# A change to a kernel

A Trainium2 kernel in raw Bass. Each change is traced through the code before it is run; then its result is given, and at the end why.

## The inputs

From the reference program:

~~~python
kernel_name = 'mk_adaln_ffn_d4_seqx_r4_18e123'
~~~

The reference program's inputs, by name, type and shape:

~~~text
x: float32 [8, 512, 256]
cond_1024: float32 [8, 256]
L0_cond_Wz: float32 [512, 256]
L0_cond_bz: float32 [256]
L0_cond_Wr: float32 [512, 256]
L0_cond_br: float32 [256]
L0_cond_Wh: float32 [512, 256]
L0_cond_bh: float32 [256]
L0_cond_Wp: float32 [256, 256]
L0_cond_bp: float32 [256]
L0_ffn_gate_w: float32 [256, 8]
L0_ffn_gate_b: float32 [8]
L0_ffn_w1: float32 [8, 256, 1024]
L0_ffn_b1: float32 [8, 1024]
L0_ffn_w2: float32 [8, 1024, 256]
L0_ffn_b2: float32 [8, 256]
L1_cond_router_W: float32 [512, 8]
L1_cond_router_bias: float32 [8]
L1_cond_w1: float32 [256, 512]
L1_cond_w3: float32 [256, 512]
L1_cond_w2: float32 [512, 256]
L1_cond_W1e: float32 [8, 256, 256]
L1_cond_W2e: float32 [8, 256, 256]
L1_ffn_w1: float32 [8, 256, 128]
L1_ffn_b1: float32 [8, 128]
L1_ffn_w2: float32 [8, 128, 256]
L1_ffn_b2: float32 [8, 256]
L1_ffn_centroids: float32 [8, 256]
L1_ffn_w_route: float32 [8, 256]
L2_cond_conv_b: float32 [256]
L2_cond_Wp: float32 [256, 128]
L2_cond_bp: float32 [128]
L2_cond_Ws: float32 [256, 64]
L2_cond_bs: float32 [64]
L2_cond_A_log: float32 [64]
L2_cond_dt_log: float32 [64]
L2_cond_Wo: float32 [64, 256]
L2_cond_bo: float32 [256]
L2_ffn_wf: float32 [256, 256]
L2_ffn_uf: float32 [256, 256]
L2_ffn_bf: float32 [256]
L2_ffn_wi: float32 [256, 256]
L2_ffn_ui: float32 [256, 256]
L2_ffn_bi: float32 [256]
L2_ffn_wc: float32 [256, 256]
L2_ffn_uc: float32 [256, 256]
L2_ffn_bc: float32 [256]
L2_ffn_wo: float32 [256, 256]
L2_ffn_uo: float32 [256, 256]
L2_ffn_bo: float32 [256]
L2_ffn_in_c: float32 [256]
L3_cond_weight: float32 [256, 256]
L3_ffn_w_router: float32 [256]
L3_ffn_W1: float32 [256, 1024]
L3_ffn_b1: float32 [1024]
L3_ffn_W2: float32 [1024, 256]
L3_ffn_b2: float32 [256]
~~~

## The kernel

This version passes the check below. Parts that the changes do not touch are left out, as marked.

~~~python
from contextlib import ExitStack
import numpy as np
import concourse.bass as bass
from concourse import mybir
F32 = mybir.dt.float32
F16 = mybir.dt.float16
U32 = mybir.dt.uint32
ALU = mybir.AluOpType
ACT = mybir.ActivationFunctionType
AX_X = mybir.AxisListType.X
P = 128
B, T, D = 8, 512, 256
KD = D // P
NTOK = B * T
STEPS = 16
TURNS = T // STEPS
CHUNK = 4
HSCALE = 256.0
WSCALE = 256.0
GSCALE = HSCALE * WSCALE
E = 8
RING = 4
TILE = 512
NTILE = NTOK // TILE
NSUB = TILE // P
# ... lines 26 to 29 left out
NBLK = NTOK // P
# ... lines 31 to 33 left out
NMAX = NTOK // ET
SIDE = (NET - NET // 2, NET // 2)
MW = 16
RW = MW + D
# ... lines 38 to 40 left out
GRING = 4
TOPK3 = T // 2
NS = 64
def build_program(nc, t, out):
    ctx = ExitStack()
    with ctx:
        def sb(name, shape, dt=F32):
            return ctx.enter_context(nc.sbuf_tensor(name, shape, dt))
        def sem(name):
            return ctx.enter_context(nc.semaphore(name))
        XT = sb("XT", [P, KD, NTOK])
        HT = sb("HT", [P, KD, NTOK])
        WA = sb("WA", [P, 8192])
        WB = sb("WB", [P, 11264])
        GB = sb("GB", [P, 8192])
        ident = sb("ident", [P, P])
        ones = sb("ones", [P, P])
        RL = 17
        row_ops = sb("row_ops", [RL, 4 * D])
# ... lines 60 to 66 stand in the diff
        part_row = sb("part_row", [2, 2])
        hid = sb("hid", [P, RING, TILE])
        hidf = hid[:].rearrange("p r c -> p (r c)")
# ... lines 70 to 75 left out
        XW = 2 * ES * RW
# ... lines 77 to 82 left out
        row_out0 = GB[:, 5120:5120 + GRING * 2 * RW].rearrange("p (n c d) -> p n c d", n=GRING, c=2)
        row_out1 = GB[:, 2816:2816 + 2 * NSUB * 2 * RW].rearrange("p (n s c d) -> p n s c d", n=2, s=NSUB, c=2)
        ZW = E * 2 * RW
        zeros = WA[:, 0:ZW]
# ... lines 87 to 89 left out
        bias_unit = WA[0:2, ZW + 3072:ZW + 3072 + STEPS * B // 2].bitcast(F16)
        strict = sb("strict", [P, P])
        gk = sb("gk", [P, 2, NBLK])
        slots = sb("slots", [P, 2, NBLK], U32)
# ... lines 94 to 187 left out
        beats = GB[:, 1536:2560].bitcast(F16).rearrange("p (s c) -> p s c", s=NSUB)
        ties = GB[:, 2560:2816].bitcast(F16).rearrange("p (s c) -> p s c", s=NSUB)
        first_row = GB[:, 2816:2820]
        rank = GB[:, 2820:2824]
        pick = GB[:, 2824:2828]
        xrow3 = WA[:, 0:1024].rearrange("p (n s d) -> p n s d", n=2, s=ES)
        hrow = WA[:, 5120:6144].rearrange("p (n d) -> p n d", n=GRING)
        b3_row = WA[:, 3648:3904]
        back = GB[:].rearrange("p (b d) -> p b d", d=D)
# ... lines 197 to 199 left out
        gdram = nc.dram_tensor("gates", [NTILE, E, TILE], F32, kind="Internal").ap()
        unscale = sb("unscale", [P, STEPS // 2, KD, B])
        hist = GB[:, 8192 - STEPS * 2 * KD * B:8192].rearrange("p (s j) -> p s j", s=STEPS)
# ... lines 203 to 211 left out
        gate_z = sb("gate_z", [P, KD * B])
        keep = sb("keep", [P, KD * B])
        mix_times = sb("mix_times", [P, 2 * KD * B])
# ... lines 215 to 226 stand in the diff
        rh_part, rh_full = sem("rh_part"), sem("rh_full")
        h_part, h_full = sem("h_part"), sem("h_full")
        e_part, e_full = sem("e_part"), sem("e_full")
        keep_ready, mix_ready = sem("keep_ready"), sem("mix_ready")
        hist_copied = sem("hist_copied")
        vc, ac = sem("vector_link"), sem("scalar_link")
        prefer_ready = sem("prefer_ready")
# ... lines 234 to 243 left out
        moved = [sem(f"rows_moved{i}") for i in range(GRING)]
# ... lines 245 to 284 left out
        MOVED = 32 * NBLK // GRING
        SENT = NSUB * 2 * 16
        ROWS3 = 2 * NET
        BLK3 = 2 * NBLK
        TURNED3 = NBLK + 2 * NTILE
# ... lines 290 to 292 left out
        def cols(j, n=TILE):
            return bass.ds(j * TILE, n)
        def cols_of(b):
            return bass.ds(b * P, P)
        class Link:
            def __init__(self, eng, link_sem):
                self.eng, self.sem, self.n = eng, link_sem, 0
            def __call__(self, ins):
# ... lines 301 to 326 stand in the diff
                one = bass.ds(e, 1)
                sp.dma_start(w0_up[i], t["L0_ffn_w1"].rearrange("e (k p) f -> p e k f", p=P)[:, one]).then_inc(w0_loaded[i], 16)
# ... lines 329 to 345 left out
            for i, (name, n) in enumerate((("L2_cond_A_log", NS), ("L2_cond_dt_log", NS), ("L2_cond_bp", 2 * NS), ("L2_cond_bs", NS))):
                column(small_all[0:n, i:i + 1], col(name, 0, n)).then_inc(w2s_loaded, 16)
            for g, name in enumerate(("bf", "bi", "bc", "bo")):
# ... lines 349 to 352 left out
            sp.wait_ge(prefer_ready, 2 * E + 7)
            for dst, name in ((wsh1, "w1"), (wsh3, "w3"), (wsh2, "w2")):
                sp.dma_start(dst, t["L1_cond_" + name].rearrange("(k p) f -> p k f", p=P)).then_inc(w1_loaded, 16)
            for l in range(2):
                chunks = xg[l][0:E * CAP].rearrange("(e c p n) d -> c p e (n d)", e=E, p=P, n=2)
                for c in range(NMAX):
                    sp.dma_start(chunks[c], zeros.rearrange("p (e q) -> p e q", e=E)).then_inc(xg_zeroed[l], 16)
                sp.dma_start(xg[l][E * CAP:].rearrange("(p n) d -> p (n d)", p=P), zeros[:, 0:2 * RW]).then_inc(xg_zeroed[l], 16)
            for c in range(2):
                sp.dma_start(picked_out.rearrange("(c p n) d -> c p (n d)", c=2, p=P)[c], zeros[:, 0:NTOK // 2 * D // P]).then_inc(xg_zeroed[1], 16)
            def load_rows(l, i, n):
                at = sp.value_load(etab[0:1, 1, bass.ds(n, 1)], min_val=0, max_val=E * NMAX)
                sp.dma_start(xrow[:, i], xg[l].rearrange("(n s p) d -> p n s d", p=P, s=ES)[:, bass.ds(at, 1)]).then_inc(xrow_loaded[i], 16)
# ... lines 366 to 444 left out
            def store_batch(j):
                sp.wait_ge(out_rows, j + 1)
                for k in range(KD):
                    sp.dma_start(orows[:, j, k], HT[:, k, j * TILE:(j + 1) * TILE]).then_inc(stored, 16)
            for j in range(B):
                for q in range(GRING):
# ... lines 451 to 456 left out
            for j in range(B - 4, B):
                store_batch(j)
# ... lines 459 to 466 stand in the diff
            nc.gpsimd.iota(dest_row[:], [[P, NBLK], [NTOK, 2]], base=YFIRST, channel_multiplier=1,
                           allow_small_or_imprecise_dtypes=True).then_inc(const_ready, 1)
            nc.gpsimd.iota(dest_turn[:], [[STEPS, NBLK], [NTOK, 2]], base=YFIRST, channel_multiplier=0,
                           allow_small_or_imprecise_dtypes=True).then_inc(const_ready, 1)
            nc.gpsimd.iota(dest_first[:], [[-B, 1 + STEPS]], base=B, channel_multiplier=1,
                           allow_small_or_imprecise_dtypes=True).then_inc(const_ready, 1)
            nc.gpsimd.iota(pad_row[:], [[ET, NET], [P, ES]], base=0, channel_multiplier=1,
                           allow_small_or_imprecise_dtypes=True).then_inc(const_ready, 1)
            nc.gpsimd.iota(tile_no[:], [[1, NET]], base=0, channel_multiplier=0,
# ... lines 476 to 485 stand in the diff
                nc.gpsimd.memset(region[:, e:e + 1], float(e * CAP)).then_inc(prefer_ready, 1)
            nc.gpsimd.memset(unscale[:], 1.0 / HSCALE).then_inc(prefer_ready, 1)
# ... lines 488 to 503 stand in the diff
                pool.wait_ge(row_ready, b + 1)
                for c in range(2):
                    nc.gpsimd.indirect_dma_start(xg[0], bass.IndirectOffsetOnAxis(ap=slots[:, c, b:b + 1], axis=0),
                                                 row_out0[:, q, c], None).then_inc(moved[q], 16)
            def history(it, half):
                n = STEPS // 2
                made = hist[:, half * n:(half + 1) * n].rearrange("p s (k b two) -> p s k b two", k=KD, two=2)[:, :, :, :, 1]
                if it >= 2:
                    pool.wait_ge(row_psum, it - 1)
# ... lines 513 to 520 stand in the diff
                    pool.wait_ge(xg_zeroed[0], ZEROED[0])
                    for b in range(GRING - 1):
                        scatter_block(b)
                if it > GRING:
                    scatter_block(it - 2)
                for half in range(2):
                    history(it, half)
            for b in range(TURNS - 2, NBLK):
                scatter_block(b)
            def store_tile(l, n, x):
# ... lines 531 to 534 left out
                for s in range(ES):
                    nc.gpsimd.indirect_dma_start(yg, bass.IndirectOffsetOnAxis(ap=y_dest[:, x, s:s + 1], axis=0),
# ... lines 537 to 542 left out
            for j in range(NTILE):
                pool.wait_ge(slots_ready, NBLK + j + 1)
                for s in range(NSUB):
                    pool.wait_ge(row_ready, NBLK + j * NSUB + s + 1)
                    for c in range(2):
                        nc.gpsimd.indirect_dma_start(xg[1], bass.IndirectOffsetOnAxis(ap=slots1[:, j % 2, s, c:c + 1], axis=0),
# ... lines 549 to 551 left out
            nc.gpsimd.memset(ssm_y1[NS:NS + 1], 1.0).then_inc(prefer_ready, 1)
            pool.sem_inc(o2_added, 4)
            with pool.Fori(0, NTILE // 2) as j2:
                for i in range(2):
                    for m in range(KD):
                        n = j2 * 4 + i * 2 + m
                        pool.wait_ge(o2_tanh, n + 1)
                        x_t = XT[:, m, cols(j2 * 2 + i)]
                        nc.gpsimd.tensor_tensor(x_t, x_t, y2[:, i, m], ALU.add).then_inc(o2_added, 1)
            pool.wait_ge(o2_added, 2 * B + 4)
            for b in range(NBLK):
                pool.wait_ge(ranked, b // NSUB + 1)
                pool.wait_ge(row_ready, BLK3 + b // 2 + 1)
                nc.gpsimd.indirect_dma_start(picked_rows, bass.IndirectOffsetOnAxis(ap=slots[:, 0, b:b + 1], axis=0),
                                             hrow[:, b % GRING], None).then_inc(moved[b % GRING], 16)
            picked = picked_out.rearrange("(b n s p) d -> p b n s d", b=B, s=ES, p=P)
            for j in range(B):
# ... lines 569 to 571 left out
                for b in range(j * NSUB, (j + 1) * NSUB):
                    nc.gpsimd.indirect_dma_start(back[:, b], None, picked_out,
                                                 bass.IndirectOffsetOnAxis(ap=slots[:, 0, b:b + 1], axis=0)
# ... lines 575 to 585 stand in the diff
                return x[:].rearrange("p (k b) -> p k b", k=KD)
            def both(x):
                return x.rearrange("p (a d) -> p a d", a=1).to_broadcast([P, 2, D])
            def block_rows(b, bank):
                q = b % GRING
                act.wait_ge(row_psum, b + 1)
                if b >= GRING:
                    act.wait_ge(moved[q], 32 * (b // GRING))
                nc.scalar.copy(row_out0[:, q, :, MW:], both(bank)).then_inc(row_ready, 1)
# ... lines 595 to 600 stand in the diff
                    act.wait_ge(r_psum, n)
                    nc.scalar.activation(flat(gate_r), gate_in(r_bank, s), ACT.Tanh, scale=0.5 / GSCALE).then_inc(r_ready, 1)
                    act.wait_ge(z_psum, n)
# ... lines 604 to 609 stand in the diff
                        block_gate(it - 1)
                    if (s + 1) % CHUNK == 0:
                        q = s // CHUNK
                        act.wait_ge(p_psum, it * (STEPS // CHUNK) + q + 1)
                        pin = p_bank[:, 0:KD * (STEPS // CHUNK) * B].rearrange("p (m c) -> p m c", m=KD)
                        nc.scalar.activation(flat(entry), pin[:, :, q * B:(q + 1) * B], ACT.Tanh, scale=1.0 / GSCALE).then_inc(p_ready, 1)
            for it in range(TURNS):
                gru_turn(it, *banks[it % 2 * 4:it % 2 * 4 + 4])
            block_rows(NBLK - 1, banks[1][:, 0:D])
            block_gate(NBLK - 1)
            link = Link(act, ac)
            def hidden(S, n, count, func, bias, done):
                act.wait_ge(S["up_psum"], count + 1)
                act.wait_ge(S["hid_used"], count + 1)
                nc.scalar.activation(hid[:, n], banks[n][:], func, bias=bias).then_inc(S[done], 1)
# ... lines 625 to 627 left out
            act.sem_inc(ffn[0]["hid_ready"], RING)
            S = ffn[0]
            def hidden_tile(i, n2):
                act.wait_ge(w0_loaded[i], n2 * 64 + 64)
                for f in range(F0):
# ... lines 633 to 635 left out
                    nc.scalar.activation(hid0[:, f], banks[f % RING][:, 0:ET], ACT.Gelu, bias=b0_up[:, i, f:f + 1]
# ... lines 637 to 646 left out
            def rows_out(j, s):
                act.wait_ge(row_psum, NBLK + 2 * j + s // 2 + 1)
                if j >= 2:
                    act.wait_ge(sent[j % 2], j // 2 * SENT)
                nc.scalar.copy(row_out1[:, j % 2, s, :, MW:], both(banks[6][:, s % 2 * D:(s % 2 + 1) * D])).then_inc(row_ready, 1)
            def score_tanh(j):
                act.wait_ge(score_in, NBLK + j + 1)
# ... lines 654 to 671 left out
            def copy_up(i, expert):
                nc.scalar.copy(w1_up[i], w1e[:, expert]).then_inc(up_copied, 1)
            def copy_down(i, expert):
                nc.scalar.copy(w1_down[i], w2e[:, expert]).then_inc(down_copied, 1)
# ... lines 676 to 699 left out
            def square(j):
                act.wait_ge(x_added, NTILE + j + 1)
                if j:
                    act.wait_ge(logit_psum, NBLK + NTILE + j)
# ... lines 704 to 706 left out
            def logits_copy(j):
                act.wait_ge(logit_psum, NBLK + NTILE + j + 1)
                if j:
                    act.wait_ge(logit_turned, j)
                nc.scalar.copy(gate_logitT, banks[7][0:RL]).then_inc(logitT_ready, 1)
# ... lines 712 to 717 left out
            def gates_copy(j):
# ... lines 719 to 721 left out
                nc.scalar.copy(gT[:, j % 2], banks[6][0:NSUB * E, 0:P]).then_inc(gT_ready, 1)
# ... lines 723 to 752 left out
            nc.scalar.activation(small2[:, 5:7], small2[:, 5:7], ACT.Ln, bias=1.0).then_inc(softplus_log, 1)
            for g in range(4):
                act.wait_ge(wz_psum, g + 1)
                nc.scalar.copy(wz[:, g], banks[g][0:NS + 1, 0:D]).then_inc(wz_ready, 1)
            for h in range(2):
                for j in range(h * HB, (h + 1) * HB):
                    c = slice(j * TILE, (j + 1) * TILE)
                    bank = banks[j % 4 * 2]
                    act.wait_ge(p2_psum, j * 2 + 1)
                    nc.scalar.activation(ssm_b[:, c], bank[0:NS], ACT.Identity, bias=small_all[0:NS, 2:3]).then_inc(ssm_taken[0], 1)
                    nc.scalar.activation(ssm_c[:, c], bank[NS:2 * NS], ACT.Tanh, bias=small_all[NS:2 * NS, 2:3]).then_inc(ssm_taken[0], 1)
# ... lines 764 to 767 left out
                nc.scalar.activation(ssm[:, c], ssm[:, c], ACT.Ln, bias=1.0).then_inc(softplus_log, 1)
            act.wait_ge(cell_ready, 2)
            act.sem_inc(gate2_ready, 6)
# ... lines 771 to 778 left out
            for m in range(KD):
                act.wait_ge(cpart_psum, m + 1)
                nc.scalar.activation(cpart[:, m], banks[6 + m][:], ACT.Identity, bias=gb2[:, 3, m:m + 1]).then_inc(cpart_ready, 1)
# ... lines 782 to 789 left out
            act.sem_inc(c3_ready, 2)
            with act.Fori(0, B // 4) as j4:
                for j, m in ((j4 * 4 + x, m) for x in range(4) for m in range(KD)):
                    act.wait_ge(c3_psum, j * 2 + m + 1 + 4)
                    nc.scalar.activation(HT[:, m, cols(j)], banks[m][:], ACT.Identity, scale=d3[:, m, bass.ds(j, 1)]).then_inc(c3_ready, 1)
            def take_scores(j):
# ... lines 796 to 798 left out
                nc.scalar.copy(srow[:, j % 2], banks[6][:]).then_inc(s3_row, 1)
            take_scores(0)
            for j in range(B):
# ... lines 802 to 807 left out
                for h in range(2):
# ... lines 809 to 812 left out
                    nc.scalar.copy(hrow[:, 2 * h:2 * h + 2].rearrange("p n d -> p (n d)"), banks[h][:]).then_inc(row_ready, 1)
                for k in range(KD):
                    act.wait_ge(base_psum, 2 * j + k + 1)
                    nc.scalar.copy(HT[:, k, j * TILE:(j + 1) * TILE], banks[4 + k][:]).then_inc(base_ready, 1)
            S = ffn[3]
            act.sem_inc(S["hid_ready"], RING)
            with act.Fori(0, B // 4) as j4:
                for j, f in ((j4 * 4 + x, f) for x in range(4) for f in range(F3)):
                    act.wait_ge(S["up_psum"], j * F3 + f + 1)
                    act.wait_ge(S["hid_used"], j * F3 + f + 1)
                    nc.scalar.activation(hid0[:, f], banks[f % RING][:, 0:ET], ACT.Gelu_apprx_tanh, bias=b3_up[:, f:f + 1]
                                         ).then_inc(S["hid_ready"], 1)
# ... lines 825 to 844 stand in the diff
                nc.vector.scalar_tensor_tensor(wpart[:, g, 1], wraw[:, g], wscale(g), wpart[:, g, 0], ALU.mult, ALU.subtract
                                               ).then_inc(wsplit, 1)
# ... lines 847 to 862 left out
            def route_block(b, logit_bank, rank_bank, total_bank):
                q = b % GRING
# ... lines 865 to 894 left out
                if b >= GRING:
                    dve.wait_ge(moved[q], 32 * (b // GRING))
# ... lines 897 to 908 left out
                for c, mask in enumerate((r_mask1, r_mask2)):
# ... lines 910 to 923 left out
            def route_turn(it):
                bank = banks[it % 2 * 4 + 3]
                return route_block(it - 1, bank[:, 64:64 + E], bank[:, 72:72 + E], bank[:, 80:80 + E])
            ROUTE_AT = {4: 3, 5: 3, 6: 3, 7: 3, 8: 1, 12: 1, 14: 3, 15: 3}
            NP = STEPS // CHUNK
# ... lines 929 to 935 stand in the diff
            link(V.tensor_scalar(dest_first[:, 0:1], dest_first[:, 0:1], float(-B), float(T), ALU.add, ALU.mult))
            link(V.scalar_tensor_tensor(dest_first[:, 0:1], dest_first[:, 1:2], 1.0 - B * T, dest_first[:, 0:1], ALU.mult, ALU.add))
# ... lines 938 to 940 left out
            for it in range(TURNS):
                if it:
                    routes.append(route_turn(it))
                for s in range(STEPS):
                    n = it * STEPS + s
# ... lines 946 to 954 left out
                    dve.wait_ge(keep_ready, n + 1)
                    nc.vector.tensor_tensor(odd(mix_plus[:]), keep[:], h, ALU.mult).then_inc(mix_ready, 1)
# ... lines 957 to 963 stand in the diff
                    nc.vector.tensor_tensor(h_low[:], odd(hist[:, s]), odd(h_high[:]), ALU.subtract).then_inc(h_part, 1)
                    if (s + 1) % CHUNK == 0:
# ... lines 966 to 969 left out
                    if it:
                        for _ in range(ROUTE_AT.get(s, 0)):
# ... lines 972 to 974 left out
            for _ in route_block(NBLK - 1, banks[0][:, 0:E], banks[2][:, 0:E], banks[3][:, 0:E]):
# ... lines 976 to 1004 left out
            dve.wait_ge(ranks_taken, NBLK)
# ... lines 1006 to 1026 left out
            dve.sem_inc(S["out_free"], 1)
# ... lines 1028 to 1053 left out
            def expert_tiles(l):
                take_rows(l, 0, 0)
                first = 4 if l == 0 else 0
# ... lines 1057 to 1079 left out
            dve.sem_inc(S["out_free"], 1)
            dve.sem_inc(S["hid_ready"], RING)
# ... lines 1082 to 1089 left out
            def shared_out(j):
# ... lines 1091 to 1095 left out
                dve.sem_inc(ffn[1]["out_done"], 1)
            wide = lambda x: x.to_broadcast([P, NSUB, E])
            def choose(j):
                dve.wait_ge(logit_psum, NBLK + j + 1)
# ... lines 1100 to 1102 left out
                dve.wait_ge(score_th, NBLK + j + 1)
# ... lines 1104 to 1107 left out
                dve.wait_ge(masks_ready, NBLK + j + 1)
# ... lines 1109 to 1126 left out
            def place(j):
                dve.wait_ge(prefix_psum, NBLK + j + 1)
                V.tensor_tensor(q_pos, banks[7][:, 64:64 + NSUB * E].rearrange("p (s e) -> p s e", e=E),
                                region[:].rearrange("p (a e) -> p a e", a=1).to_broadcast([P, NSUB, E]), ALU.add).then_inc(ranks_taken, 1)
                dve.wait_ge(ranks_taken, NBLK + j + 1)
# ... lines 1132 to 1143 left out
            for j in range(NTILE):
# ... lines 1145 to 1151 left out
                else:
                    dve.wait_ge(prefix_psum, NBLK + NTILE + 1)
# ... lines 1154 to 1175 left out
            def gates(j):
# ... lines 1177 to 1182 left out
            dve.sem_inc(S["out_free"], 1)
            dve.sem_inc(S["hid_ready"], RING)
# ... lines 1185 to 1209 left out
            def mixture_tile(j):
# ... lines 1211 to 1233 left out
                dve.sem_inc(S["out_done"], 1)
# ... lines 1235 to 1288 left out
            dve.sem_inc(o2_sum, 4)
# ... lines 1290 to 1306 left out
            with dve.Fori(0, B // 2) as j2:
                for i in range(2):
                    j = j2 * 2 + i
                    dve.wait_ge(c3_psum, j * 2 + 2)
                    for k in range(KD):
                        V.tensor_scalar(hid[:, 2 * i + k], XT[:, k, cols(j)], ys3[:, k, bass.ds(j, 1)], None, ALU.mult).then_inc(xs3_ready, 1)
            link(V.memset(first_row, -float(TILE)))
            def compare(j):
                row = srow[:, j % 2]
                dve.wait_ge(s3_row, j + 1)
                for s in range(NSUB):
                    V.tensor_tensor(smask[:, s], row[:, s * P:(s + 1) * P], ident[:], ALU.mult).then_inc(own, 1)
# ... lines 1319 to 1323 left out
                V.tensor_tensor(x_t, x_t, HT[:, :, j * TILE:(j + 1) * TILE], ALU.add).then_inc(xh_sum, 1)
# ... lines 1325 to 1347 left out
            dve.sem_inc(S["out_free"], 1)
            dve.wait_ge(xgT_psum, ROWS3 + 1)
            V.tensor_copy(flat(xgT[:, 0]), banks[6][:]).then_inc(xgT_ready, 1)
            def finish_batch(j):
                for q in range(NSUB):
                    dve.wait_ge(moved[q], MOVED3 + 16 * B + 16 * (j + 1))
                    at = HT[:, q // 2, j * TILE + q % 2 * D:j * TILE + (q % 2 + 1) * D]
                    b = j * NSUB + q
                    ins = V.scalar_tensor_tensor(at, back[:, b], gk[:, 0, b:b + 1], at, ALU.mult, ALU.add)
# ... lines 1357 to 1359 left out
            for j in range(B):
# ... lines 1361 to 1365 left out
                for m in range(ES):
                    ins = V.tensor_tensor(yrow[:, j % 2, m], banks[4 + m][:, 0:D], b3_row, ALU.add)
                ins.then_inc(S["out_free"], 1)
                if j:
                    finish_batch(j - 1)
# ... lines 1371 to 1391 stand in the diff
            def projections(it, r_bank, z_bank, c_bank, p_bank):
                gate_banks = (r_bank, z_bank, c_bank, p_bank)
                def bias(g, m):
                    w = W if g < 3 else NP * B
                    nc.tensor.matmul(gate_banks[g][:, m * w:(m + 1) * w], gbias_part[:, g, m * P:(m + 1) * P], bias_unit[:, 0:w],
                                     start=m == 0, stop=False, skip_group_check=True)
                def inputs(g, m, k):
                    nc.tensor.matmul(gate_banks[g][:, m * W:(m + 1) * W], wx[:, g, k, m * P:(m + 1) * P],
                                     xview[:, k, bass.ds(it * STEPS, STEPS)], start=False, stop=False, skip_group_check=True)
                return bias, inputs
            def recur(bank, g, width, s, part, wait):
                for a in range(2):
                    if wait:
                        wait(a)
                    for m in range(KD):
                        for k in range(KD):
                            for w in range(2 - a):
                                last = nc.tensor.matmul(bank[:, m * width + s * B:m * width + (s + 1) * B],
                                                        wpart[:, g, w, k, m * P:(m + 1) * P],
                                                        part[a][:, k * B:(k + 1) * B],
                                                        start=False, stop=True, skip_group_check=True)
# ... lines 1413 to 1419 stand in the diff
                if k == KD - 1:
                    i.then_inc(logit_psum, 1)
            def block_turn(b, o, k, first):
                if k == 0 and not first:
                    pe.wait_ge(logits_taken, b + 1)
                i = nc.tensor.matmul(o[:, k * P:(k + 1) * P], hturn[:, b % 2, k], ident[:],
                                     start=first and k == 0, stop=k == KD - 1, is_transpose=True, skip_group_check=True)
                if k == KD - 1:
                    i.then_inc(row_psum, 1)
            def block_ranks(b, o, w, first):
                if w is strict:
                    pe.wait_ge(masks_ready, b + 1)
                    if not first:
                        pe.wait_ge(row_ready, b + 1)
# ... lines 1434 to 1442 stand in the diff
                        inputs(g, m, k)
                if it:
                    b = it - 1
                    if s in (2, 3):
                        block_logits(b, p_bank[:, 64:64 + E], s - 2, False)
                    if s in (6, 7):
                        block_turn(b, p_bank[:, 128:128 + D], s - 6, False)
                    if s == 12:
# ... lines 1451 to 1462 stand in the diff
                        wait = lambda a: pe.wait_ge(e_part, (it * NP + s // CHUNK) * 2 + a + 1)
                    else:
                        wait = lambda a: pe.wait_ge(h_part, (n - 1) * 2 + a + 1)
# ... lines 1466 to 1472 stand in the diff
                        if it and s == 11:
                            pe.wait_ge(row_ready, it)
                        recur(gates[3], 3, NP * B, s // CHUNK, h_parts,
# ... lines 1476 to 1487 stand in the diff
            pe.wait_ge(p_ready, TURNS * NP + 1)
            b = NBLK - 1
            for k in range(KD):
                block_logits(b, banks[0][:, 0:E], k, True)
            for k in range(KD):
                block_turn(b, banks[1][:, 0:D], k, True)
# ... lines 1494 to 1498 left out
            for k in range(KD):
                nc.tensor.transpose(banks[7][:, k * 2 * E:k * 2 * E + E], cent[:, half_of(k)], ident[0:E, 0:E])
                last = nc.tensor.transpose(banks[7][:, k * 2 * E + E:(k + 1) * 2 * E], route[:, half_of(k)], ident[0:E, 0:E])
# ... lines 1502 to 1508 left out
            pe.sem_inc(S["hid_used"], F0)
# ... lines 1510 to 1542 left out
            def turn_pair(l, j):
                pe.wait_ge(pair_summed, l * NTILE + j + 1)
                if l == 0 and j:
                    pe.wait_ge(row_ready, NBLK + j * NSUB)
                    pe.wait_ge(ranks_taken, NBLK + j)
# ... lines 1548 to 1554 left out
            def turn_rows(j, h):
                if h == 0:
                    pe.wait_ge(x_added, j + 1)
                else:
                    pe.wait_ge(row_ready, NBLK + j * NSUB + 2)
# ... lines 1560 to 1570 left out
            def ranks(j):
                pe.wait_ge(masks_ready, NBLK + j + 1)
# ... lines 1573 to 1579 left out
                nc.tensor.matmul(o, ones[:], q_total.rearrange("p (a e) -> p a e", a=1).to_broadcast([P, NSUB, E]),
                                 start=False, stop=True, skip_group_check=True).then_inc(prefix_psum, 1)
# ... lines 1582 to 1587 left out
            pe.sem_inc(S["hid_used"], RING)
# ... lines 1589 to 1668 left out
            def turn_gates(j):
                pe.wait_ge(gates_ready, j + 1)
                pe.wait_ge(x_added, NTILE + j + 1)
                nc.tensor.transpose(banks[6][0:NSUB * E, 0:P], g_w[:, j % 2].rearrange("p e s -> p (e s)"), ident[:]).then_inc(gT_psum, 1)
            S = ffn[2]
            pe.sem_inc(S["hid_used"], RING)
# ... lines 1675 to 1753 left out
            pe.wait_ge(prefer_ready, 2 * E + 8)
# ... lines 1755 to 1792 left out
            pe.sem_inc(c3_psum, 4)
# ... lines 1794 to 1817 left out
            for j in range(B):
                if j + 1 < B:
                    scores(j + 1)
                for h in range(2):
                    if j:
                        pe.wait_ge(row_ready, BLK3 + 2 * j + h - 1)
                    turn_batch(j, HT, h, banks[h]).then_inc(row_psum, 1)
                pe.wait_ge(xh_sum, j + 1)
                for h in range(2):
                    if j:
                        pe.wait_ge(base_ready, 2 * j + h - 1)
                    turn_batch(j, XT, h, banks[4 + h]).then_inc(base_psum, 1)
# ... lines 1830 to 1839 left out
            pe.sem_inc(S["hid_used"], F3)
# ... lines 1841 to 1882 left out
~~~

## The check

Each version is built for the chip and then run in the instruction-level simulator with its race detector on. The run must end, and the outputs must be finite and agree with the reference within bounds. A version can fail by a data race, a semaphore race, a deadlock, NaN or inf, wrong values, a read of memory that it has not written, or a refusal by the build. The simulator fills memory that was never written with NaN and refuses most reads of bytes that still belong to an earlier tile.

## Change 1, to the kernel above

~~~diff
--- before.py
+++ after.py
@@ -60,7 +60,7 @@
         condrow = row_ops[0:B, 0:D]
         condT = sb("condT", [P, KD, B])
         banks = [ctx.enter_context(nc.psum_tensor(f"bank{i}", [P, 512], F32)) for i in range(8)]
-        xstage = GB[:].rearrange("p (n s d) -> p n s d", n=B, s=NSUB)
+        xstage = HT[:].rearrange("p k c -> p (k c)").rearrange("p (n s d) -> p n s d", n=B, s=NSUB)
         wx = WB[:, 0:1536].rearrange("p (g k m) -> p g k m", g=3, k=KD)
         wraw = WB[:, 1536:3584].rearrange("p (g k m) -> p g k m", g=4, k=KD)
         wpart = WB[:, 4096:6144].bitcast(F16).rearrange("p (g n k m) -> p g n k m", g=4, n=2, k=KD)
@@ -215,12 +215,13 @@
         mix_plus = sb("mix_plus", [P, 2 * KD * B])
         const_ready = sem("const_ready")
         x_loaded = [sem(f"x_loaded{i}") for i in range(B // 2)]
-        xT_psum = [sem(f"xT_psum{k}") for k in range(KD)]
-        xT_copied = [sem(f"xT_copied{k}") for k in range(KD)]
+        x_rest = sem("x_rest")
+        xT_psum = sem("xT_psum")
+        xT_copied = sem("xT_copied")
         gru_w_loaded = sem("gru_w_loaded")
         gru_b_loaded = sem("gru_b_loaded")
         row_made = sem("row_made")
-        wsplit, wsplit_high = sem("wsplit"), sem("wsplit_high")
+        wsplit, wsplit_high, wx_scaled = sem("wsplit"), sem("wsplit_high"), sem("wx_scaled")
         condT_psum = sem("condT_psum")
         r_psum, z_psum, c_psum, p_psum = (sem(f"{n}_psum") for n in "rzcp")
         r_ready, z_ready, c_ready, p_ready = (sem(f"{n}_ready") for n in "rzcp")
@@ -301,26 +302,20 @@
                 ins.then_inc(self.sem, 1)
                 self.n += 1
                 self.eng.wait_ge(self.sem, self.n)
-        NSPLIT = 4 + 3 + 1
+        NSPLIT = 4 + 1
+        XFIRST = B // 2
+        XTURNS = NBLK - B - 1
         wscale = lambda g: WSCALE / (2 if g == 2 else 1)
         block = ctx.enter_context(nc.Block())
         @block.sync
         def _(sp):
             xrows = t["x"].rearrange("b (s p) d -> p b s d", p=P)
-            def load_x(j):
-                sp.dma_start(xstage[:, j], xrows[:, j]).then_inc(x_loaded[j // 2], 16)
+            for j in range(B):
+                sp.dma_start(xstage[:, j, 0], xrows[:, j, 0]).then_inc(x_loaded[j // 2], 16)
             for g, n in enumerate(("br", "bz", "bh", "bp")):
                 sp.dma_start(gbias[:, g], t["L0_cond_" + n].rearrange("(a m) -> a m", a=1).partition_broadcast(2)).then_inc(gru_b_loaded, 16)
-            for j in range(B // 2):
-                load_x(j)
-            sp.dma_start(condrow, t["cond_1024"]).then_inc(gru_w_loaded, 16)
-            for g, n in enumerate(("Wr", "Wz", "Wh")):
-                w = t["L0_cond_" + n].rearrange("(k p) m -> p k m", p=P)
-                sp.dma_start(wx[:, g], w[:, 0:KD]).then_inc(gru_w_loaded, 16)
-                sp.dma_start(wraw[:, g], w[:, KD:]).then_inc(gru_w_loaded, 16)
-            sp.dma_start(wraw[:, 3], t["L0_cond_Wp"].rearrange("(k p) m -> p k m", p=P)).then_inc(gru_w_loaded, 16)
-            for j in range(B // 2, B):
-                load_x(j)
+            for j in range(B):
+                sp.dma_start(xstage[:, j, 1:], xrows[:, j, 1:]).then_inc(x_rest, 16)
             def column(dst, src):
                 return sp.dma_start(dst, src, allow_slow_non_contiguous=True)
             def load_expert(i, e):
@@ -459,8 +454,14 @@
             sp.wait_ge(stored, B * KD * 16)
         @block.gpsimd
         def _(pool):
+            nc.gpsimd.memset(ident[:], 0.0).then_inc(row_made, 1)
             nc.gpsimd.memset(part_row[:, 0:1], 0.0).then_inc(row_made, 1)
             nc.gpsimd.memset(part_row[:, 1:2], 1.0).then_inc(row_made, 1)
+            pool.wait_ge(row_made, 3)
+            nc.gpsimd.affine_select(out=ident[:], in_=ident[:], compare_op=ALU.not_equal, fill=1.0, base=0,
+                                    pattern=[[-1, P]], channel_multiplier=1).then_inc(row_made, 1)
+            nc.gpsimd.memset(part_row[0:1, 0:1], 1.0).then_inc(row_made, 1)
+            nc.gpsimd.memset(part_row[0:1, 1:2], 0.0).then_inc(row_made, 1)
             nc.gpsimd.memset(bias_unit, WSCALE).then_inc(const_ready, 1)
             nc.gpsimd.memset(mix_times[:], 0.0).then_inc(const_ready, 1)
             nc.gpsimd.memset(ones16[:], 1.0).then_inc(const_ready, 1)
@@ -476,10 +477,6 @@
                            allow_small_or_imprecise_dtypes=True).then_inc(const_ready, 1)
             nc.gpsimd.iota(tile_first[:], [[ET, NMAX]], base=0, channel_multiplier=0,
                            allow_small_or_imprecise_dtypes=True).then_inc(const_ready, 1)
-            pool.wait_ge(row_made, 2)
-            nc.gpsimd.memset(part_row[0:1, 0:1], 1.0).then_inc(row_made, 1)
-            nc.gpsimd.memset(part_row[0:1, 1:2], 0.0).then_inc(row_made, 1)
-            nc.gpsimd.memset(ident[:], 0.0).then_inc(row_made, 1)
             nc.gpsimd.memset(ones[:], 1.0).then_inc(const_ready, 1)
             for e in range(E):
                 nc.gpsimd.memset(prefer[:, e:e + 1], float(E - e)).then_inc(prefer_ready, 1)
@@ -488,16 +485,11 @@
             nc.gpsimd.memset(rw[:, 2], 0.0).then_inc(prefer_ready, 1)
             nc.gpsimd.memset(rsq[:], 0.0).then_inc(prefer_ready, 1)
             nc.gpsimd.memset(strict[:], 1.0).then_inc(prefer_ready, 1)
-            nc.gpsimd.memset(zeros, 0.0).then_inc(prefer_ready, 1)
-            pool.wait_ge(prefer_ready, 2 * E + 5)
+            pool.wait_ge(prefer_ready, 2 * E + 4)
             nc.gpsimd.affine_select(out=strict[:], in_=strict[:], compare_op=ALU.is_gt, fill=0.0, base=0,
                                     pattern=[[1, P]], channel_multiplier=-1).then_inc(prefer_ready, 1)
             nc.gpsimd.memset(rsq[:, :, RL - 1:RL], 1.0).then_inc(prefer_ready, 1)
-            pool.wait_ge(row_made, 5)
-            nc.gpsimd.affine_select(out=ident[:], in_=ident[:], compare_op=ALU.not_equal, fill=1.0, base=0,
-                                    pattern=[[-1, P]], channel_multiplier=1).then_inc(const_ready, 1)
-            pool.sem_inc(hist_copied, 2)
-            hview = HT[:].rearrange("p k (b t) -> p t k b", b=B)
+            nc.gpsimd.memset(zeros, 0.0).then_inc(prefer_ready, 1)
             def scatter_block(b):
                 q = b % GRING
                 pool.wait_ge(slots_ready, b + 1)
@@ -513,8 +505,8 @@
                 pool.wait_ge(h_full, it * STEPS + (half + 1) * n)
                 nc.gpsimd.tensor_tensor(hturn[:, it % 2].rearrange("p k (s b) -> p s k b", b=B)[:, half * n:(half + 1) * n], made, unscale[:],
                                         ALU.mult).then_inc(hist_copied, 1)
-                nc.gpsimd.tensor_tensor(hview[:, it * STEPS + half * n:it * STEPS + (half + 1) * n], made, unscale[:],
-                                        ALU.mult).then_inc(hist_copied, 1)
+            nc.gpsimd.memset(row_out0[:, :, :, 2:RW - D], 0.0).then_inc(const_ready, 1)
+            pool.wait_ge(const_ready, 11)
             pool.sem_inc(hist_copied, 2)
             for it in range(TURNS):
                 if it == GRING + 1:
@@ -575,11 +567,17 @@
                                                  ).then_inc(moved[b % GRING], 16)
         @block.scalar
         def _(act):
+            for g, n in enumerate(("Wr", "Wz", "Wh")):
+                w = t["L0_cond_" + n].rearrange("(k p) m -> p k m", p=P)
+                nc.scalar.dma_start(wx[:, g], w[:, 0:KD]).then_inc(gru_w_loaded, 16)
+                nc.scalar.dma_start(wraw[:, g], w[:, KD:]).then_inc(gru_w_loaded, 16)
+            nc.scalar.dma_start(wraw[:, 3], t["L0_cond_Wp"].rearrange("(k p) m -> p k m", p=P)).then_inc(gru_w_loaded, 16)
+            nc.scalar.dma_start(condrow, t["cond_1024"]).then_inc(gru_w_loaded, 16)
             act.wait_ge(gru_w_loaded, 8 * 16)
+            for g in range(3):
+                nc.scalar.mul(wx[:, g], wx[:, g], GSCALE).then_inc(wx_scaled, 1)
             for g in range(4):
                 nc.scalar.mul(wpart[:, g, 0], wraw[:, g], wscale(g)).then_inc(wsplit_high, 1)
-            for g in range(3):
-                nc.scalar.mul(wx[:, g], wx[:, g], GSCALE).then_inc(wsplit, 1)
             def gate_in(b, s):
                 return b[:, 0:2 * STEPS * B].rearrange("p (m c) -> p m c", m=KD)[:, :, s * B:(s + 1) * B]
             def flat(x):
@@ -595,6 +593,10 @@
             def block_gate(b):
                 act.wait_ge(score_in, b + 1)
                 nc.scalar.activation(r_t, r_d, ACT.Tanh, scale=0.5).then_inc(score_th, 1)
+            xblocks = XT[:].rearrange("p k (b s c) -> p k b s c", b=B, s=NSUB)
+            def copy_x(q, turned):
+                act.wait_ge(xT_psum, XFIRST + q - B + 1)
+                nc.scalar.copy(xblocks[:, :, q % B, q // B], turned.rearrange("p (k c) -> p k c", k=KD)).then_inc(xT_copied, 1)
             def gru_turn(it, r_bank, z_bank, c_bank, p_bank):
                 for s in range(STEPS):
                     n = it * STEPS + s + 1
@@ -604,6 +606,10 @@
                     nc.scalar.activation(flat(gate_z), gate_in(z_bank, s), ACT.Tanh, scale=0.5 / GSCALE).then_inc(z_ready, 1)
                     act.wait_ge(c_psum, n)
                     nc.scalar.activation(even(mix_plus[:]).rearrange("p (k b) -> p k b", k=KD), gate_in(c_bank, s), ACT.Tanh, scale=1.0 / GSCALE).then_inc(c_ready, 1)
+                    if it == 0 and s == 6:
+                        copy_x(B, banks[7][:, 0:2 * P])
+                    if it < XTURNS and s == 14:
+                        copy_x(it + B + 1, banks[4 - it % 2 * 4][:, 256:256 + 2 * P])
                     if it and s == 8:
                         block_rows(it - 1, p_bank[:, 128:128 + D])
                     if it and s == 11:
@@ -825,20 +831,19 @@
         @block.vector
         def _(dve):
             link = Link(dve, vc)
-            for k in range(KD):
-                dve.sem_inc(xT_copied[k], 1)
             dve.wait_ge(gru_b_loaded, 4 * 16)
-            dve.wait_ge(row_made, 4)
+            dve.wait_ge(row_made, 6)
             link(nc.vector.tensor_scalar(gbias, gbias, HSCALE, None, ALU.mult))
             link(nc.vector.tensor_copy(gbias_hi, gbias))
             link(nc.vector.tensor_tensor(gbias_rest, gbias, gbias_hi, ALU.subtract))
             link(nc.vector.tensor_scalar(gbias_rest, gbias_rest, part_row[:, 1:2], None, ALU.mult))
             nc.vector.scalar_tensor_tensor(gbias_part, gbias_hi, part_row[:, 0:1], gbias_rest, ALU.mult, ALU.add
                                            ).then_inc(wsplit, 1)
-            with dve.Fori(0, B) as j:
-                for k in range(KD):
-                    dve.wait_ge(xT_psum[k], j + 1)
-                    nc.vector.tensor_copy(XT[:, k, bass.ds(j * T, T)], banks[4 + k][:]).then_inc(xT_copied[k], 1)
+            xblocks = XT[:].rearrange("p k (b s c) -> p k b s c", b=B, s=NSUB)
+            for q in range(XFIRST):
+                dve.wait_ge(xT_psum, q + 1)
+                nc.vector.tensor_copy(xblocks[:, :, 2 * q:2 * q + 2, 0], banks[4 + q][:].rearrange("p (k b c) -> p k b c", k=KD, b=2)
+                                      ).then_inc(xT_copied, 1)
             dve.wait_ge(gru_w_loaded, 8 * 16)
             for g in range(4):
                 dve.wait_ge(wsplit_high, g + 1)
@@ -929,7 +934,7 @@
             split_entry(1)
             dve.wait_ge(rw_loaded, 9 * 16)
             dve.wait_ge(prefer_ready, 2 * E + 7)
-            dve.wait_ge(const_ready, 11)
+            dve.wait_ge(const_ready, 10)
             link(V.tensor_copy(r_base[:], region[:]))
             link(V.tensor_scalar(dest_first[:, 2:], dest_first[:, 2:], 0.0, None, ALU.is_ge))
             link(V.tensor_reduce(dest_first[:, 1:2], dest_first[:, 2:], AX_X, ALU.add))
@@ -957,7 +962,7 @@
                     dve.wait_ge(c_ready, n + 1)
                     dve.wait_ge(mix_ready, n + 1)
                     if s % (STEPS // 2) == 0:
-                        dve.wait_ge(hist_copied, (it * 2 + 1 + s // (STEPS // 2)) * 2)
+                        dve.wait_ge(hist_copied, it * 2 + 1 + s // (STEPS // 2))
                     nc.vector.tensor_tensor_scan(h_high[:], mix_times[:], mix_plus[:], 0.0, ALU.mult, ALU.add).then_inc(h_part, 1)
                     nc.vector.tensor_tensor_scan(hist[:, s], mix_times[:], mix_plus[:], 0.0, ALU.mult, ALU.add).then_inc(h_full, 1)
                     dve.wait_ge(h_full, n + 1)
@@ -1371,21 +1376,20 @@
             finish_batch(B - 1)
         @block.tensor
         def _(pe):
-            pe.wait_ge(const_ready, 11)
-            for j in range(B):
-                pe.wait_ge(x_loaded[j // 2], 2 * 16)
+            pe.wait_ge(row_made, 4)
+            for q in range(XFIRST):
+                pe.wait_ge(x_loaded[q], 2 * 16)
                 for k in range(KD):
-                    pe.wait_ge(xT_copied[k], j + 1)
-                    for s in range(NSUB):
-                        last = nc.tensor.transpose(banks[4 + k][:, s * P:(s + 1) * P], xstage[:, j, s, k * P:(k + 1) * P], ident[:])
-                    last.then_inc(xT_psum[k], 1)
+                    for b in range(2):
+                        at = (k * 2 + b) * P
+                        last = nc.tensor.transpose(banks[4 + q][:, at:at + P], xstage[:, 2 * q + b, 0, k * P:(k + 1) * P], ident[:])
+                last.then_inc(xT_psum, 1)
             pe.wait_ge(gru_w_loaded, 8 * 16)
+            pe.wait_ge(xT_copied, XFIRST)
             for k in range(KD):
                 last = nc.tensor.transpose(banks[6][:, k * B:(k + 1) * B], condrow[:, k * P:(k + 1) * P], ident[0:B, 0:B])
             last.then_inc(condT_psum, 1)
-            for k in range(KD):
-                pe.wait_ge(xT_copied[k], B + 1)
-            pe.wait_ge(wsplit, NSPLIT)
+            pe.wait_ge(const_ready, 10)
             xview = XT[:].rearrange("p k (b t) -> p k t b", b=B)
             NP = STEPS // CHUNK
             W = STEPS * B
@@ -1413,7 +1417,7 @@
                 return last
             def block_logits(b, o, k, first):
                 if k == 0:
-                    pe.wait_ge(hist_copied, 4 * b + 8)
+                    pe.wait_ge(hist_copied, 2 * b + 4)
                     pe.wait_ge(rw_loaded, 9 * 16)
                 i = nc.tensor.matmul(o, hturn[:, b % 2, k], rw[:, 0, k, 0:E],
                                      start=first and k == 0, stop=k == KD - 1, skip_group_check=True)
@@ -1434,9 +1438,17 @@
                 i = nc.tensor.matmul(o, w[:], r_w, start=first, stop=True, skip_group_check=True)
                 if w is ones:
                     i.then_inc(prefix_psum, 1)
-            def beside_step(it, s, bias, inputs, p_bank):
+            def turn_x(q, k, bank, o, first):
+                pe.wait_ge(x_rest, B * 16)
+                i = nc.tensor.matmul(bank[:, o + k * P:o + (k + 1) * P], xstage[:, q % B, q // B, k * P:(k + 1) * P], ident[:],
+                                     start=first, stop=True, is_transpose=True, skip_group_check=True)
+                if k == KD - 1:
+                    i.then_inc(xT_psum, 1)
+            def beside_step(it, s, bias, inputs, p_bank, x_bank):
+                if it == 0 and s == STEPS - 1:
+                    pe.wait_ge(xT_copied, XFIRST + 1)
                 if it + 1 < TURNS:
-                    for g, m in {0: ((0, 0), (0, 1)), 2: ((1, 0),), 3: ((1, 1),), 6: ((2, 0),), 7: ((2, 1),), 12: ((3, 0),), 13: ((3, 1),)}.get(s, ()):
+                    for g, m in {0: ((0, 0), (0, 1)), 2: ((1, 0),), 3: ((1, 1),), 6: ((2, 0),), 7: ((2, 1),), 15: ((3, 0), (3, 1))}.get(s, ()):
                         bias(g, m)
                     for g, m, k in {1: ((0, 0, 0),), 4: ((0, 1, 0),), 5: ((0, 1, 1),), 8: ((1, 0, 1),), 9: ((1, 1, 0),), 10: ((1, 1, 1),),
                                     11: ((2, 0, 0),), 14: ((2, 1, 0),)}.get(s, ()):
@@ -1451,12 +1463,18 @@
                         block_ranks(b, p_bank[:, 72:72 + E], strict, False)
                     if s == 13:
                         block_ranks(b, p_bank[:, 80:80 + E], ones, False)
+                if it < XTURNS and s in (12, 13):
+                    turn_x(it + B + 1, s - 12, x_bank, 256, False)
+                if it == 0 and s in (4, 5):
+                    turn_x(B, s - 4, banks[7], 0, s == 4)
             def beside_chunk(it, s, inputs):
                 if it + 1 < TURNS:
                     inputs(*{3: (0, 0, 1), 7: (1, 0, 0), 11: (2, 0, 1), 15: (2, 1, 1)}[s])
             def gru_turn(it, gates, next_gates):
                 bias, inputs = projections((it + 1) & (TURNS - 1), *next_gates)
                 h_parts, rh_parts = (odd(h_high[:]), h_low[:]), (rhpart[:, 0], rhpart[:, 1])
+                if it:
+                    pe.wait_ge(xT_copied, XFIRST + 1 + min(it, XTURNS))
                 for s in range(STEPS):
                     n = it * STEPS + s
                     if s % CHUNK == 0:
@@ -1466,7 +1484,7 @@
                     recur(gates[0], 0, W, s, h_parts, wait).then_inc(r_psum, 1)
                     recur(gates[1], 1, W, s, h_parts, None).then_inc(z_psum, 1)
                     recur(gates[2], 2, W, s, rh_parts, lambda a: pe.wait_ge(rh_part, n * 2 + a + 1)).then_inc(c_psum, 1)
-                    beside_step(it, s, bias, inputs, gates[3])
+                    beside_step(it, s, bias, inputs, gates[3], next_gates[0])
                     if (s + 1) % CHUNK == 0:
                         if it and s == STEPS - 1:
                             pe.wait_ge(ranks_taken, it)
@@ -1476,12 +1494,16 @@
                               lambda a: pe.wait_ge(h_part, n * 2 + a + 1)).then_inc(p_psum, 1)
                         beside_chunk(it, s, inputs)
             bias, inputs = projections(0, *banks[0:4])
+            pe.wait_ge(wsplit, 1)
             for g in range(4):
+                if g < 3:
+                    pe.wait_ge(wx_scaled, g + 1)
                 for m in range(KD):
                     bias(g, m)
                     if g < 3:
                         for k in range(KD):
                             inputs(g, m, k)
+            pe.wait_ge(wsplit, NSPLIT)
             for it in range(TURNS):
                 a = it % 2 * 4
                 gru_turn(it, banks[a:a + 4], banks[4 - a:8 - a])
~~~

### Trace

1. Hunks in order:
 - `xstage` moves from GB to HT.
 - Semaphores `x_rest`, `wx_scaled`, scalar `xT_psum` and `xT_copied` appear. `NSPLIT` becomes 5, `XFIRST` 4, `XTURNS` 32-8-1 = 23.
 - sync loads block 0 of each batch, then the rest. Gate weights and `condrow` load on the scalar queue.
 - gpsimd builds `ident` first under `row_made`, moves the `zeros` memset, drops `hview`, and adds a `row_out0` padding memset.
 - scalar scales `wx` first and adds `copy_x`.
 - vector copies four banks of turned x, then waits `const_ready` 10 and halved `hist_copied` counts.
 - tensor turns 8 blocks up front and 24 inside the turns, moves the p bias to s = 15, and splits the waits before the first projections.

2. Does the new `xstage` fit? HT holds 2*4096 = 8192 words per partition, and n*s*d = 8*4*256 = 8192. The `j, 0` and `j, 1:` pieces are disjoint. Each `x_loaded[q]` gets two DMAs and PE waits for 32, the full count. `x_rest` gets 8*16 = 128 and PE waits for `B * 16`. The Trainium skill's page "DMA: Bandwidth & Descriptors" says only the full count proves that data landed, and both waits are full.

3. `row_made`: ident memset, two `part_row` memsets = 3, then `pool.wait_ge(row_made, 3)`, the select = 4, two row-0 memsets = 6. The wait orders the select and the overlapping row memsets. PE waits for 4 and DVE for 6. Could increment 5 stand in for 4? All come from one Pool stream, and the Trainium skill's "PSUM" page describes the GpSimd queue as strict FIFO. DVE's later use of `ident` is covered by its wait for 6.

4. `const_ready`: bias_unit, mix_times, ones16 = 3; six iotas = 9; ones = 10; the new memset = 11. PE and DVE need the first ten. Pool waits for 11 before any scatter, so the padding is written before the DMA reads it. `prefer_ready`: 16 + unscale, rw, rsq, strict = 20 = `2 * E + 4`; select 21, rsq column 22, zeros 23. The readers at `2 * E + 7` still get zeros.

5. Gate weights: 3*2+1+1 = 8 DMAs, and the waits ask for 8*16. `wx_scaled` reaches g+1 after that gate's multiply, before `inputs(g, ...)`. `wsplit` 1 is DVE's `gbias_part`; its four later increments are the split weights, giving 5 = `NSPLIT`, awaited before `recur`. The scalar multiplies no longer share that semaphore, so the early wait for 1 has only DVE's ordered increments.

6. First turns: q = 0 writes bank 4 with k,b at 128-column places, 512 in all, one bank. DVE's `p (k b c)` view matches and lands in batches 0 and 1, block 0. Banks 4 to 7 each have one copier. `condT` reuses bank 6 only after `xT_copied >= 4`.

7. Are tokens present when the projections read them? Turn 7 projects turn 8, tokens 128 to 143, which needs q = 8 to 15. Its entry wait is 4+1+7 = 12, which is four first copies plus eight block copies (q = 8 and q = 9 in turn 0, through q = 15 in turn 6). Turn 15 waits for 20: blocks through 23. Turn 23 waits for 4+1+23 = 28: blocks through 31. Turn 22 turns q = 31, the last. Turn 0 reads tokens 16 to 31, already in block 0.

8. Bank use for `turn_x`. Turn 0, s = 12 and 13: next r bank is 4, columns 256 to 511. ACT reads `banks[4 - 0]`, the same columns; in odd turns both name bank 0. Projections occupy 0 to 255, and r input work ends at s = 5. Bias (0,0) at s = 0 has start=True and clears the bank's bits, so the fp32 transposes with start=False overwrite clear columns. The Trainium skill's "PSUM" page gives the bank-wide clearing and the setting of written columns. Since no second start is issued, r's partial sums keep their bits.

9. Can ACT read bank 4 while PE writes it? After s = 13 PE's side work goes to banks 6 and 7. Its next bank-4 write is turn 1's `recur`, behind `xT_copied >= 6`, which includes q = 9. For a middle turn, 9, the block is q = 18, and turn 10 waits for 15 = 4 + q 8 through 18. No collision remains.

10. Bank 7 in turn 0: s = 4 starts the bank, s = 5 adds columns 128 to 255, ACT copies at s = 6. The p bias is now at s = 15, after `xT_copied >= 5`. If it had remained at s = 12 it would have preceded that wait. Its start=True leaves columns 64 and up clear for turn 1's logits and block turns. In later turns the other p bank's ranks were taken the turn before, through `ranks_taken`.

11. Could `copy_x` deadlock? ACT at s = 6 wants `xT_psum` 5, made by PE at s = 5. At s = 14 it wants 6, made at s = 13. `turn_x` itself waits only for `x_rest`. Every awaited event is earlier, so no cycle forms.

12. `hist_copied`: sem_inc 2, then one per half. DVE needs 1 and 2 in turn 0, then 3 in turn 1, which means history(0,0) is done. `block_logits(0)` needs 4, both halves. The last, b = 31, needs 66 = 2+64. All reachable. A left-out waiter with an old total cannot be judged.

13. Who reads the h values formerly put in HT? The printed GRU consumers take `hturn`. The printed later readers of HT are in layer 3, which first writes it with `nc.scalar.activation(HT[:, m, cols(j)]`. Earlier layers' uses of HT are among lines left out, so nothing printed shows a stale reader.

14. Moving `xstage` also removes GB's initialisation. `row_out0` spans 5120 to 7295; its columns 2 to 15 get the new memset, columns 16 up come from ACT, and the writers of 0 and 1 are left out. `row_out1` spans 2816 to 7167, and its own padding below 5120 formerly held staged x. Intermediate writers of that range, or a padding memset, would be in left-out lines. The printed code does not establish a failure, but this is the largest residual exposure.

15. Weighing: the riskiest new access is ACT's read of the next r bank, closed by the entry wait `XFIRST + 1 + min(it, XTURNS)`. All printed counts balance. What remains is an unseen consumer of old HT or unwritten GB padding. The forecast is a pass, with that reservation.

Verdict before the run: it passes the check (chance of passing: 70 in 100).

### Result

The version read memory that it had not written, or went out of bounds.

~~~text
RuntimeError: Attempt to read data for sbuf tensor GB (id: 10) accessed memory that's partially uninitialized
~~~

## Trying a fix

Step 14 found it. The message's GB is the memory whose staging disappeared; `row_out1` rows 0 to 8 have padding below 5120 that the scatter to `xg[1]` likely reads unwritten. A repair must fill those nine paddings early, as `xstage` did, before GB's later users.

~~~diff
--- before.py
+++ after.py
@@ -507,5 +507,6 @@
                                         ALU.mult).then_inc(hist_copied, 1)
             nc.gpsimd.memset(row_out0[:, :, :, 2:RW - D], 0.0).then_inc(const_ready, 1)
-            pool.wait_ge(const_ready, 11)
+            nc.gpsimd.memset(GB[:, 2816:2816 + 9 * RW].rearrange("p (n d) -> p n d", d=RW)[:, :, 2:MW], 0.0).then_inc(const_ready, 1)
+            pool.wait_ge(const_ready, 12)
             pool.sem_inc(hist_copied, 2)
             for it in range(TURNS):
~~~

The last filled padding is 4994 to 5007, apart from `row_out0`; rows 9 to 15 fall inside what `row_out0` has written. Pool waits for 12 before `hist_copied` starts, so the GRU's later stages follow the fill, and the waits for 10 still count the same increments. The risks are a left-out early use of GB at 2816 to 5007, or another unwritten range of GB elsewhere. A pass is more likely than not. Chance of passing: 72 in 100.

The patched version passed the check.

The run confirms that filling the nine paddings ends the refusal; no chip ran it. It does not single out the reader: the scatter's source is in left-out lines, so naming it was a guess. The patch cures the fault by writing the bytes and keeps the change whole. "A repair must fill those nine paddings early" is too strong: a later fill, ordered before the layer-1 scatter and against other users of `GB`, would also serve.

## Why change 1 failed

The rule comes from the check: a version can fail by a read of bytes that were never written, even where their values are not used.

Before the change, `xstage = GB[:]...` and its loads filled all 8192 words, so every later view started on written bytes. Hunk 1 takes that cover away, and hunk 7 gives it back only to the padding of `row_out0`.

Likely only the checker objects: in the passing kernel that padding likely held leftover data, not zeros, and the outputs were right. No chip run shows it.

The trace in hindsight. Step 14 reached the place, then let it go as a "residual exposure", leaving room for some other writer in left-out lines. Three printed facts deserved more weight. `rows_out` writes only `row_out1[:, j % 2, s, :, MW:]`. The scatter of the sister buffer sends whole rows, `row_out0[:, q, c]`. The same change adds a memset for exactly that kind of padding in `row_out0`, which suggests that the removed staging was the cover. The row arithmetic, 2816 + 8 * 272 = 4992, would have shown that nine rows' padding lies below `row_out0`, where this memset does not reach; the patched version fills it.

Step 15 then ranked ACT's read of the next r bank as riskiest, although its waits were already counted out, and forecast a pass. The counts in steps 4, 7 and 12 hold on recount: ten `const_ready` increments before the new one, `xT_copied` 12 on entering turn 7, and `hist_copied` 66 for the last block.

To carry over. When a full-buffer load moves away from a shared buffer, list every later view of the old buffer and check who writes each column that is read, the padding of rows sent whole included; a new memset for one view need not cover an overlapping view with another start.
